# A change to a kernel

A Trainium2 kernel in Tile for eight cores. Each change is traced through the code before it is run; then its result is given, and at the end why.

## The inputs

From the reference program:

~~~python
kernel_name = 'mk_adaln_d1_jaxref_r4_ee8f5a'
_drawn_inputs = setup_float32
def setup_float32(seed: int=0):
    np.random.seed(seed)
    _w = jnp.asarray
    def _L0_attn_setup():
        import jax, jax.numpy as jnp
        import numpy as np
        DIM = 256
        HEADS = 16
        HEAD_DIM = DIM // HEADS
        SCALE = float(HEAD_DIM ** (-0.25))
        ROPE_BASE = 10000.0
        def apply_rope(x):
            B, N, H, D = x.shape
            half = D // 2
            inv_freq = 1.0 / ROPE_BASE ** (jnp.arange(half, dtype=jnp.float32) / half)
            freqs = jnp.arange(N, dtype=jnp.float32)[:, None] * inv_freq[None, :]
            cos = jnp.cos(freqs)[None, :, None, :].astype(x.dtype)
            sin = jnp.sin(freqs)[None, :, None, :].astype(x.dtype)
            x1, x2 = (x[..., :half], x[..., half:])
            return jnp.concatenate([x1 * cos - x2 * sin, x1 * sin + x2 * cos], axis=-1)
        key = jax.random.key(0)
        k1, k2, k3 = jax.random.split(key, 3)
        x = jax.random.normal(k1, (4, 1024, DIM), dtype=jnp.float32)
        w_qkv = jax.random.normal(k2, (DIM, 3 * DIM), dtype=jnp.float32) * 0.02
        w_out = jax.random.normal(k3, (DIM, DIM), dtype=jnp.float32) * 0.02
        return {'x': x, 'w_qkv': w_qkv, 'w_out': w_out}
    _L0_attn_in = _L0_attn_setup()
    def _L0_ffn_setup():
        import jax, jax.numpy as jnp
        import numpy as np
        B, S, D, H, E = (2, 512, 256, 1024, 8)
        key = jax.random.key(0)
        k0, k1, k2, k3 = jax.random.split(key, 4)
        x = jax.random.normal(k0, (B, S, D), dtype=jnp.float32)
        router_w = jax.random.normal(k1, (E, D), dtype=jnp.float32) * 0.02
        w1 = jax.random.normal(k2, (E, D, H), dtype=jnp.float32) * 0.02
        w2 = jax.random.normal(k3, (E, H, D), dtype=jnp.float32) * 0.02
        return {'x': x, 'router_w': router_w, 'w1': w1, 'w2': w2}
    _L0_ffn_in = _L0_ffn_setup()
    _L0_c = _w((lambda *s: np.random.randn(*s).astype(np.float32) * 0.05)(8, 256))
    _L0_wmod = _w((lambda *s: np.random.randn(*s).astype(np.float32) * 0.05)(256, 6 * 256) * 256 ** (-0.5))
    _d = {'L0_attn_x': _L0_attn_in['x'], 'L0_attn_w_qkv': _L0_attn_in['w_qkv'], 'L0_attn_w_out': _L0_attn_in['w_out'], 'L0_ffn_router_w': _L0_ffn_in['router_w'], 'L0_ffn_w1': _L0_ffn_in['w1'], 'L0_ffn_w2': _L0_ffn_in['w2'], 'L0_c': _L0_c, 'L0_wmod': _L0_wmod}
    _x0 = _d['L0_attn_x']
    _d['L0_attn_x'] = jax.random.normal(jax.random.fold_in(jax.random.key(0), 1), (8, 512, 256), dtype=_x0.dtype)
    del _x0
    return _d
def setup_float32(seed=0):
    import zlib
    import numpy as np
    out = dict(_drawn_inputs(seed))
    spreads = {}
    factors = {'L0_attn_w_qkv': 8.0,
     'L0_attn_w_out': 8.0,
     'L0_ffn_router_w': 3.299,
     'L0_ffn_w1': 2.946,
     'L0_ffn_w2': 2.867,
     'L0_c': 2.839,
     'L0_wmod': 2.832}
    for name, (base, spread) in spreads.items():
        noise = np.random.default_rng([zlib.crc32(name.encode()), seed]).standard_normal(out[name].shape)
        drawn = base * np.exp(spread * noise) if base else spread * noise
        out[name] = jnp.asarray(drawn.astype(out[name].dtype))
    for name, factor in factors.items():
        out[name] = (out[name] * factor).astype(out[name].dtype)
    return out
def setup_inputs():
    return {k: jnp.asarray(v).astype(jnp.bfloat16) for k, v in setup_float32(0).items()}
~~~

## The kernel

This version passes the check below.

~~~python
import contextlib
import numpy as np
import concourse.bass as bass
import concourse.tile as tile
from concourse import mybir
from concourse.kernels.custom_comms.operand import get_peer_info
from concourse.libnrt import PhysicalAddress, logical_to_physical_core_id
F32 = mybir.dt.float32
I32 = mybir.dt.int32
U32 = mybir.dt.uint32
BF16 = mybir.dt.bfloat16
ALU = mybir.AluOpType
ACT = mybir.ActivationFunctionType
AX = mybir.AxisListType
P = 128
NT = 4
H = 16
E = 8
CAP = 192
MESH = ("core_a", "core_b", "hbm")
ORDER = """
en0 si1 zs.0 si2 zs.1 zm.0 si3 zs.2 zl.0 si4 zm.1 zr.0 zm.2 sl mc0 zl.1 z.0 zr.1 mo0 zl.2 tp.0 z.1 zr.2 sr
ha.0 tp.1 hbv.0 z.2 qk.0 ha.1 zs.3 hb.1 tp.2 zm.3 v.0 qkb.0 hbv.2 qk.1 ha.2 zl.3 vc.0 tb.0 tva.0 t1.0 zr.3
qk.2 qkb.1 z.3 zz.0 tp.3 v.2 t1.1 tb.1 qkb.2 hbv.3 gp ex.0 t1.2 tb.2 vc.2 ha.3 rt v.1 em.0 rla.0 ta.2 qk.3
gsg vc.1 rc ta.1 ph.0 ga zz.2 qkb.3 kt.0 st.0 zz.1 qt.0 kea.0 ta.3 v.3 bd.0 koa.0 mc1 qcv.0 rla.2 tb.3 rl.1
S.0.0 gb ex.1 mo1 vi.0 wo1 mv.0.0 ma.0.1 ex.2 em.1 mg.0.1 S.0.1 ph.1 vc.3 av.0.0 em.2 wo0 ma.0.3 qt.1 ph.2
st.1 kt.1 ma.0.2 qcv.1 av.0.1 mg.0.3 rsc kea.1 kt.2 bd.1 vi.1 mg.0.2 koa.1 av.0.3 t1.3 st.2 kea.2 qt.2 zz.3
koa.2 S.1.1 bd.2 qc.2 av.0.2 rb mv.1.3 ma.1.2 vi.2 rla.3 dn.0 mg.1.2 S.1.0 dr.0 rr ob.0 ex.3 rb2 mv.1.1
ma.1.0 ot.0 av.1.2 av.1.3 em.3 oc.0 S.2.0 mg.1.0 ph.3 a.0 rbc mv.2.0 ma.2.1 kt.3 qt.3 xs.0 av.1.0 mg.2.1
koa.3 S.2.1 qcv.3 kea.3 av.1.1 xm.0 mv.2.2 ma.2.3 av.2.1 zt.0 xl.0 dn.1 mg.2.3 S.3.0 dr.1 xr.0 zc.0 ob.1
av.2.2 av.2.0 ma.3.0 nm.0 av.2.3 c2.0 ot.1 l.0 dn.2 ma.3.1 mg.3.0 dr.2 ob.2 oc.1 xcv.0 mg.3.1 S.3.1 lb.0 a.1
tx.0 ma.3.2 mv.3.3 ot.2 zt.1 xc.1 ty.0 ng.0 el.0 mg.3.2 oc.2 tm.0 xs.1 vi.3 av.3.0 zc.1 ts.0 av.3.1 xm.1
av.3.2 bg.0 z2.0 av.3.3 xl.1 pp.0 a.2 dn.3 xr.1 dr.3 zt.2 ob.3 xc.2 ps.0 nm.1 ot.3 xs.2 zc.2 l.1 oc.3 c2.1
pm.0.0 xm.2 z2.1 xl.2 a.3 lb.1 xr.2 tx.1 zt.3 ty.1 ng.1 el.1 xs.3 l.2 xm.3 zc.3 nm.2 tm.1 xl.3 ts.1 bg.1
xr.3 c2.2 l.3 gp1 w w z2.2 xc.3 gc1 lb.2 nm.3 tx.2 c2.3 ty.2 ng.2 el.2 pp.1 w w w w w tm.2 lb.3 ts.2 tx.3
bg.2 pp.2 w w w w w w ty.3 ng.3 el.3 ps.1 tm.3 ps.2 ts.3 pm.1.0 bg.3 pp.3 pm.2.0 ps.3 pm.3.0 z2.3
"""
def input_shard_spec():
    return {"L0_attn_x": (MESH, None, None), "L0_c": (MESH, None)}
def _consts():
    import ml_dtypes
    p = np.arange(P)
    cols = {}
    cols["ident"] = np.eye(P)
    cols["tri"] = (p[:, None] <= p[None, :]).astype(np.float32)
    cols["tris"] = (p[:, None] < p[None, :]).astype(np.float32)
    cols["ones"] = np.ones((P, P))
    cols["iota"] = np.broadcast_to(np.arange(CAP)[None, :], (P, CAP))
    bd = np.zeros((P, 8, 17))
    for h in range(8):
        bd[16 * h : 16 * h + 16, h, :] = 1
    cols["bd"] = bd.reshape(P, 136)
    inv = 1.0 / 10000.0 ** (np.arange(8, dtype=np.float32) / 8)
    fr = np.arange(512, dtype=np.float32)[:, None] * inv[None, :].astype(np.float32)
    co, si = 0.5 * np.cos(fr), 0.5 * np.sin(fr)
    cols["cos"] = np.concatenate([co, co], 1).reshape(NT, P, 16).transpose(1, 0, 2).reshape(P, 64)
    cols["sin"] = np.concatenate([-si, si], 1).reshape(NT, P, 16).transpose(1, 0, 2).reshape(P, 64)
    off, parts, o = {}, [], 0
    for k, v in cols.items():
        off[k] = (o, o + v.shape[1])
        o += v.shape[1]
        parts.append(v)
    cb = np.concatenate(parts, 1).astype(ml_dtypes.bfloat16)
    fcols = {
        "identf": np.eye(P),
        "me": ((p // 16) % 2 == 0).astype(np.float32)[:, None],
        "mo": ((p // 16) % 2 == 1).astype(np.float32)[:, None],
        "pio": p.astype(np.float32)[:, None],
        "pio2": (128 + p % 64).astype(np.float32)[:, None],
        "eps": np.full((P, 1), 1e-5),
    }
    foff, parts, o = {}, [], 0
    for k, v in fcols.items():
        foff[k] = (o, o + v.shape[1])
        o += v.shape[1]
        parts.append(v)
    cf = np.concatenate(parts, 1).astype(np.float32)
    return cb, off, cf, foff
def kernel(tc, ins, outs):
    nc = tc.nc
    x_d = ins["L0_attn_x"][0]
    c_d = ins["L0_c"]
    out_d = outs[0]
    cb_np, off, cf_np, foff = _consts()
    cb_d = nc.inline_tensor(cb_np, name="kconst_b")
    cf_d = nc.inline_tensor(cf_np, name="kconst_f")
    pcd = nc.dram_tensor("pcd", [2 * E, 512], BF16)
    with tc.sbuf_pool(name="w", bufs=1) as wp, tc.sbuf_pool(name="s", bufs=2) as sp:
        es, es2 = contextlib.ExitStack(), contextlib.ExitStack()
        fr = es.enter_context(tc.sbuf_pool(name="fr", bufs=1))
        fs = es.enter_context(tc.sbuf_pool(name="fs", bufs=2))
        xb = fr.tile([P, NT, 256], BF16, name="xb")
        nc.sync.dma_start(out=xb[:], in_=x_d.rearrange("(i p) d -> p i d", p=P))
        ccol = wp.tile([P, 2], BF16, name="ccol")
        nc.scalar.dma_start(out=ccol[:], in_=c_d[0, :].rearrange("(k p) -> p k", p=P))
        cb = wp.tile([P, cb_np.shape[1]], BF16, name="cb")
        nc.gpsimd.dma_start(out=cb[:], in_=cb_d[:, :])
        wm = fr.tile([P, 2, 1536], BF16, name="wm")
        wmv = ins["L0_wmod"].rearrange("(k p) n -> p k n", p=P)
        nc.sync.dma_start(out=wm[:, :, 0:512], in_=wmv[:, :, 0:512])
        wqkv = fr.tile([P, 2, 768], BF16, name="wqkv")
        nc.sync.dma_start(out=wqkv[:], in_=ins["L0_attn_w_qkv"].rearrange("(k p) n -> p k n", p=P))
        cf = wp.tile([P, cf_np.shape[1]], F32, name="cf")
        nc.gpsimd.dma_start(out=cf[:], in_=cf_d[:, :])
        nc.sync.dma_start(out=wm[:, :, 512:1536], in_=wmv[:, :, 512:1536])
        wo = fr.tile([P, 2, 256], BF16, name="wo")
        nc.sync.dma_start(out=wo[:], in_=ins["L0_attn_w_out"].rearrange("(k p) n -> p k n", p=P))
        rw = wp.tile([E, 256], BF16, name="rw")
        nc.sync.dma_start(out=rw[:], in_=ins["L0_ffn_router_w"][:, :])
        w1 = wp.tile([P, E, 2, 1024], BF16, name="w1")
        w2 = wp.tile([P, E, 8, 256], BF16, name="w2")
        for e in range(E):
            nc.sync.dma_start(out=w1[:, e], in_=ins["L0_ffn_w1"][e].rearrange("(k p) n -> p k n", p=P))
            nc.sync.dma_start(out=w2[:, e], in_=ins["L0_ffn_w2"][e].rearrange("(k p) n -> p k n", p=P))
        def C(n):
            return cb[:, off[n][0] : off[n][1]]
        def Fc(n):
            return cf[:, foff[n][0] : foff[n][1]]
        nc.scalar.preload_act_table_set("natural_log_exp_and_others")
        qT = fr.tile([P, 2, 512], BF16, name="qT")
        kE = fr.tile([P, 2, 512], BF16, name="kE")
        kO = fr.tile([P, 2, 512], BF16, name="kO")
        hT = fr.tile([P, 2, 512], BF16, name="hT")
        vx = [fr.tile([P, H, 17], BF16, name=f"vx{i}") for i in range(NT)]
        for i in range(NT):
            nc.gpsimd.memset(vx[i][:, :, 16:17], 1.0)
        eps = wp.tile([P, 1], F32, name="eps")
        nc.vector.memset(eps[:], 1e-5)
        x1 = wp.tile([P, NT, 256], F32, name="x1")
        z2b = wp.tile([P, NT, 256], BF16, name="z2b")
        onesf = fr.tile([P, P], F32, name="onesf")
        nc.gpsimd.memset(onesf[:], 1.0)
        mcol = wp.tile([P, 4, 2], F32, name="mcol")
        gB = wp.tile([P, 2, 256], F32, name="gB")
        wog = fr.tile([P, 2, 256], BF16, name="wog")
        mv1 = fr.tile([P, NT, 2], F32, name="mv1")
        mv2 = fr.tile([P, NT, 2], F32, name="mv2")
        rs1 = fr.tile([P, NT], F32, name="rs1")
        rs2 = fr.tile([P, NT], F32, name="rs2")
        lg = wp.tile([P, NT, E], F32, name="lg")
        mx = wp.tile([P, NT, 8], F32, name="mx")
        m2 = wp.tile([P, NT, 8], F32, name="m2")
        mk = wp.tile([P, NT, E], F32, name="mk")
        sel = wp.tile([P, NT, E], BF16, name="sel")
        big = wp.tile([P, NT, E], F32, name="big")
        pc = wp.tile([P, NT, 2 * E], F32, name="pc")
        pos, cw = pc[:, :, 0:E], pc[:, :, E : 2 * E]
        nc.vector.memset(m2[:], -3.0e38)
        rwT = wp.tile([P, 2, E], F32, name="rwT")
        rwS = wp.tile([P, 2, E], F32, name="rwS")
        rbias = wp.tile([P, 2, E], F32, name="rbias")
        neg = wp.tile([P, NT], F32, name="neg")
        el = wp.tile([P, NT, E], F32, name="el")
        zsum = wp.tile([P, NT], F32, name="zsum")
        Pm = wp.tile([P, NT, E, CAP], BF16, name="Pm")
        tt = {}
        def T(name, shape, dt, key):
            tt[key] = fr.tile(shape, dt, name=name + "_" + str(key[1]))
            return tt[key]
        with (
            tc.psum_pool(name="pmm", bufs=3) as pmm,
            tc.psum_pool(name="ptr", bufs=2) as ptr,
            tc.psum_pool(name="pS", bufs=2) as pS,
            tc.psum_pool(name="pst", bufs=1) as pst,
        ):
            st_ps = pst.tile([P, 2, 136], F32, name="st_ps")
            ops = {}
            def op(fn):
                ops[fn.__name__] = fn
                return fn
            V, A, G, M = nc.vector, nc.scalar, nc.gpsimd, nc.tensor
            sil = wp.tile([P, 2], F32, name="sil")
            silh = wp.tile([P, 2], BF16, name="silh")
            sill = wp.tile([P, 2], F32, name="sill")
            en = wp.tile([P, 2], F32, name="en")
            silR = fr.tile([P, 2, 2, P], BF16, name="silR")
            @op
            def en0():
                A.activation(out=en[:], in_=ccol[:], func=ACT.Exp, scale=-1.0)
            @op
            def si1():
                V.tensor_scalar(en[:], en[:], 1.0, None, ALU.add)
            @op
            def si2():
                V.reciprocal(en[:], en[:])
            @op
            def si3():
                V.tensor_tensor(sil[:], en[:], ccol[:], ALU.mult)
            @op
            def si4():
                V.tensor_copy(silh[:], sil[:])
            @op
            def sl():
                V.tensor_tensor(sill[:], sil[:], silh[:], ALU.subtract)
            @op
            def sr():
                for k in range(2):
                    A.activation(out=silR[:, 0, k, :], in_=C("ones"), func=ACT.Copy, scale=sil[:, k : k + 1])
                    A.activation(out=silR[:, 1, k, :], in_=C("ones"), func=ACT.Copy, scale=sill[:, k : k + 1])
            def mod_mm(pair):
                t = pmm.tile([P, 4], F32, name="mc_ps", tag="mm")
                tt["mc", pair] = t
                for vi in range(2):
                    v = (0, 1, 3, 4)[2 * pair + vi]
                    for dh in range(2):
                        for k in range(2):
                            M.matmul(
                                t[:, 2 * vi + dh : 2 * vi + dh + 1],
                                lhsT=wm[:, k, v * 256 + dh * P : v * 256 + dh * P + P],
                                rhs=silh[:, k : k + 1],
                                start=(k == 0),
                                stop=(k == 1),
                            )
            def mod_out(pair):
                t = tt["mc", pair]
                V.tensor_scalar(mcol[:, 2 * pair + 1], t[:, 2:4], 1.0, None, ALU.add)
                V.tensor_copy(mcol[:, 2 * pair], t[:, 0:2])
            for pair in range(2):
                ops[f"mc{pair}"] = lambda pair=pair: mod_mm(pair)
                ops[f"mo{pair}"] = lambda pair=pair: mod_out(pair)
            gab = fr.tile([P, 256], F32, name="gab")
            gs = fr.tile([P, 256], F32, name="gs")
            gc = wp.tile([P, 256], F32, name="gc")
            gs1 = wp.tile([P, 256], F32, name="gs1")
            gab1 = wp.tile([P, 256], F32, name="gab1")
            def gate_mm(gi, pool, tag):
                t = tt["g", gi] = pool.tile([P, 256], F32, name="g_ps", tag=tag)
                v = (2, 5)[gi]
                n = 0
                for hl in range(2):
                    for k in range(2):
                        M.matmul(
                            t[:],
                            lhsT=silR[:, hl, k, :],
                            rhs=wm[:, k, v * 256 : v * 256 + 256],
                            start=(n == 0),
                            stop=(n == 3),
                        )
                        n += 1
            @op
            def gp():
                gate_mm(0, pmm, "mm")
            @op
            def ga():
                A.activation(out=gab[:], in_=tt["g", 0][:], func=ACT.Abs, scale=2.0)
            @op
            def gsg():
                V.tensor_scalar(gs[:], tt["g", 0][:], 0.0, 0.5, ALU.is_ge, ALU.subtract)
            @op
            def gb():
                V.scalar_tensor_tensor(gB[:, 0], gab[:], 0.5, gs[:], ALU.max, ALU.mult)
            @op
            def gp1():
                gate_mm(1, pS, "S")
            @op
            def gc1():
                A.copy(gc[:], tt["g", 1][:])
                A.activation(out=gab1[:], in_=tt["g", 1][:], func=ACT.Abs, scale=2.0)
            def gate1():
                V.tensor_scalar(gs1[:], gc[:], 0.0, 0.5, ALU.is_ge, ALU.subtract)
                V.scalar_tensor_tensor(gB[:, 1], gab1[:], 0.5, gs1[:], ALU.max, ALU.mult)
            for k in range(2):
                ops[f"wo{k}"] = lambda k=k: G.tensor_tensor(wog[:, k], wo[:, k], gB[:, 0], ALU.mult)
            @op
            def rt():
                t = tt["r", 0] = ptr.tile([P, 2, E], BF16, name="r_ps", tag="tr")
                for k in range(2):
                    M.transpose(t[:, k, :], rw[:, k * P : k * P + P], C("ident")[0:E, 0:E])
            @op
            def rc():
                V.tensor_copy(rwT[:], tt["r", 0][:])
            @op
            def rsc():
                for k in range(2):
                    V.tensor_scalar(rwS[:, k], rwT[:, k], mcol[:, 3, k : k + 1], None, ALU.mult)
            @op
            def rb():
                t = tt["b", 0] = ptr.tile([1, 2, E], F32, name="b_ps", tag="tr")
                for k in range(2):
                    M.matmul(t[:, 0], lhsT=mcol[:, 2, k : k + 1], rhs=rwT[:, k], start=(k == 0), stop=(k == 1))
                for k in range(2):
                    M.matmul(t[:, 1], lhsT=onesf[:, 0:1], rhs=rwS[:, k], start=(k == 0), stop=(k == 1))
            brow = fr.tile([1, 2, E], F32, name="brow")
            @op
            def rr():
                V.tensor_copy(brow[:], tt["b", 0][:])
            @op
            def rb2():
                t = tt["b", 1] = ptr.tile([P, 2, E], F32, name="b2_ps", tag="tr")
                M.matmul(
                    t[:].rearrange("p a b -> p (a b)"),
                    lhsT=onesf[0:1, :],
                    rhs=brow[:].rearrange("p a b -> p (a b)"),
                    start=True,
                    stop=True,
                )
            @op
            def rbc():
                V.tensor_copy(rbias[:], tt["b", 1][:])
            def stats(key, i, src):
                t = T("bst" + key, [P, 6], F32, ("st" + key, i))
                V.bn_stats(t[:], src)
            def aggr(key, mv, i):
                V.bn_aggr(mv[:, i, :], tt["st" + key, i][:])
            def rstd1(key, mv, i):
                t = T("lnv" + key, [P, 1], F32, ("lnv" + key, i))
                A.activation(out=t[:], in_=mv[:, i, 1:2], func=ACT.Ln, bias=eps[:])
            def rstd2(key, rs, i):
                A.activation(out=rs[:, i : i + 1], in_=tt["lnv" + key, i][:], func=ACT.Exp, scale=-0.5)
            def tile_ops(i):
                tsl = slice(i * P, i * P + P)
                state = {"first": True, "left": 4}
                def zs():
                    stats("1", i, xb[:, i, :])
                def zm():
                    aggr("1", mv1, i)
                def zl():
                    rstd1("1", mv1, i)
                def zr():
                    rstd2("1", rs1, i)
                def z():
                    t = T("z1", [P, 256], BF16, ("z1", i))
                    V.tensor_scalar(t[:], xb[:, i, :], mv1[:, i, 0:1], rs1[:, i : i + 1], ALU.subtract, ALU.mult)
                def tp():
                    t = tt["tp", i] = ptr.tile([P, 2, P], BF16, name="t_ps", tag="tr")
                    for k in range(2):
                        M.transpose(t[:, k, :], tt["z1", i][:, k * P : k * P + P], C("ident"))
                def ha():
                    V.tensor_scalar(
                        hT[:, 0, tsl], tt["tp", i][:, 0, :], mcol[:, 1, 0:1], mcol[:, 0, 0:1], ALU.mult, ALU.add
                    )
                def haa():
                    A.activation(
                        out=hT[:, 0, tsl],
                        in_=tt["tp", i][:, 0, :],
                        func=ACT.Identity,
                        scale=mcol[:, 1, 0:1],
                        bias=mcol[:, 0, 0:1],
                    )
                def hbv():
                    V.tensor_scalar(
                        hT[:, 1, tsl], tt["tp", i][:, 1, :], mcol[:, 1, 1:2], mcol[:, 0, 1:2], ALU.mult, ALU.add
                    )
                def hb():
                    A.activation(
                        out=hT[:, 1, tsl],
                        in_=tt["tp", i][:, 1, :],
                        func=ACT.Identity,
                        scale=mcol[:, 1, 1:2],
                        bias=mcol[:, 0, 1:2],
                    )
                def qk():
                    t = tt["qk", i] = pmm.tile([P, 512], F32, name="qk_ps", tag="mm")
                    for k in range(2):
                        M.matmul(t[:], lhsT=hT[:, k, tsl], rhs=wqkv[:, k, 0:512], start=(k == 0), stop=(k == 1))
                def qkb():
                    t = T("qkb", [P, 32, 2, 8], BF16, ("qkb", i))
                    A.copy(t[:].rearrange("p a b c -> p (a b c)"), tt["qk", i][:])
                def v():
                    t = tt["v", i] = pmm.tile([P, 256], F32, name="v_ps", tag="mm")
                    for k in range(2):
                        M.matmul(t[:], lhsT=hT[:, k, tsl], rhs=wqkv[:, k, 512:768], start=(k == 0), stop=(k == 1))
                def vc():
                    A.copy(vx[i][:, :, 0:16], tt["v", i][:].rearrange("p (h d) -> p h d", d=16))
                def vcv():
                    V.tensor_copy(vx[i][:, :, 0:16], tt["v", i][:].rearrange("p (h d) -> p h d", d=16))
                def t1():
                    cosb = C("cos")[:, i * 16 : i * 16 + 16].unsqueeze(1).broadcast_to([P, 32, 16])
                    t = T("t1", [P, 32, 16], BF16, ("t1", i))
                    V.tensor_tensor(t[:], tt["qkb", i][:].rearrange("p a b c -> p a (b c)"), cosb, ALU.mult)
                def rot(hf, eng):
                    if ("t2", i) not in tt:
                        T("t2", [P, 32, 2, 8], BF16, ("t2", i))
                    sinb = C("sin")[:, i * 16 + 8 * hf : i * 16 + 8 * hf + 8].unsqueeze(1).broadcast_to([P, 32, 8])
                    eng.tensor_tensor(tt["t2", i][:, :, hf], tt["qkb", i][:, :, 1 - hf], sinb, ALU.mult)
                def ta():
                    rot(0, G)
                def tb():
                    rot(1, G)
                def tva():
                    rot(0, V)
                def tvb():
                    rot(1, V)
                def zz():
                    a = tt["t1", i][:].rearrange("p a b -> p (a b)")
                    V.tensor_tensor(a, a, tt["t2", i][:].rearrange("p a b c -> p (a b c)"), ALU.add)
                def ex():
                    t = T("ex", [P, 512], BF16, ("ex", i))
                    A.activation(out=t[:], in_=tt["t1", i][:].rearrange("p a b -> p (a b)"), func=ACT.Exp)
                def rl():
                    a = tt["t1", i][:].rearrange("p a b -> p (a b)")
                    V.tensor_scalar(tt["t2", i][:].rearrange("p a b c -> p (a b c)"), a, 0.0, None, ALU.max)
                def rla():
                    a = tt["t1", i][:].rearrange("p a b -> p (a b)")
                    A.activation(out=tt["t2", i][:].rearrange("p a b c -> p (a b c)"), in_=a, func=ACT.Relu)
                def em():
                    V.tensor_scalar(tt["ex", i][:], tt["ex", i][:], 1.0, None, ALU.min)
                def ph():
                    e = tt["ex", i]
                    V.tensor_tensor(e[:], e[:], tt["t2", i][:].rearrange("p a b c -> p (a b c)"), ALU.add)
                def st():
                    for half in range(2):
                        M.matmul(
                            st_ps[:, half, :],
                            lhsT=tt["ex", i][:, 256 + half * P : 256 + half * P + P],
                            rhs=vx[i][:, half * 8 : half * 8 + 8, :].rearrange("p a b -> p (a b)"),
                            start=(i == 0 and half == 0),
                            stop=(i == NT - 2),
                            skip_group_check=True,
                        )
                def bd():
                    t = T("bd", [P, 2, 136], BF16, ("bd", i))
                    V.tensor_tensor(t[:], st_ps[:], C("bd").unsqueeze(1).broadcast_to([P, 2, 136]), ALU.mult)
                def kt():
                    t = tt["k", i] = ptr.tile([P, 2, P], BF16, name="k_ps", tag="tr")
                    for k in range(2):
                        M.transpose(t[:, k, :], tt["ex", i][:, 256 + k * P : 256 + k * P + P], C("ident"))
                def qt():
                    t = tt["q", i] = ptr.tile([P, 2, P], BF16, name="q_ps", tag="tr")
                    for k in range(2):
                        M.transpose(t[:, k, :], tt["ex", i][:, k * P : k * P + P], C("ident"))
                def qc():
                    A.copy(qT[:, :, tsl], tt["q", i][:])
                def qcv():
                    V.tensor_copy(qT[:, :, tsl], tt["q", i][:])
                def ke():
                    V.tensor_scalar(kE[:, :, tsl], tt["k", i][:], Fc("me"), None, ALU.mult)
                def ko():
                    V.tensor_scalar(kO[:, :, tsl], tt["k", i][:], Fc("mo"), None, ALU.mult)
                def kea():
                    A.activation(out=kE[:, :, tsl], in_=tt["k", i][:], func=ACT.Copy, scale=Fc("me"))
                def koa():
                    A.activation(out=kO[:, :, tsl], in_=tt["k", i][:], func=ACT.Copy, scale=Fc("mo"))
                def S(h):
                    for j in (2 * h, 2 * h + 1):
                        tt["S", i, j] = pS.tile([P, 4, P], F32, name="S", tag="S")
                    for idx in range(4):
                        half, par = idx // 2, idx % 2
                        for j in (2 * h, 2 * h + 1):
                            M.matmul(
                                tt["S", i, j][:, idx, :],
                                lhsT=(kE, kO)[par][32 * j : 32 * j + 32, half, tsl],
                                rhs=qT[32 * j : 32 * j + 32, half, tsl],
                                start=True,
                                stop=True,
                            )
                def mv_(j):
                    sm = tt["sm", i, j] = fs.tile([P, 4, P], BF16, name="sm", bufs=10)
                    V.tensor_tensor(
                        sm[:], tt["S", i, j][:], C("tri").unsqueeze(1).broadcast_to([P, 4, P]), ALU.mult
                    )
                def ma(j):
                    sm = tt["sm", i, j] = fs.tile([P, 4, P], BF16, name="sm", bufs=10)
                    A.copy(sm[:], tt["S", i, j][:])
                def mg(j):
                    sm = tt["sm", i, j]
                    G.affine_select(
                        out=sm[:],
                        in_=sm[:],
                        pattern=[[0, 4], [1, P]],
                        compare_op=ALU.is_ge,
                        fill=0.0,
                        base=0,
                        channel_multiplier=-1,
                    )
                def vi():
                    t = tt["o", i] = pmm.tile([P, H, 17], F32, name="o_ps", tag="mm")
                    if i == 0:
                        return
                    for half in range(2):
                        M.matmul(
                            t[:, half * 8 : half * 8 + 8, :].rearrange("p a b -> p (a b)"),
                            lhsT=qT[:, half, tsl],
                            rhs=tt["bd", i - 1][:, half, :],
                            start=(half == 0),
                            stop=False,
                            skip_group_check=True,
                        )
                    state["first"] = False
                def av(j):
                    state["left"] -= 1
                    for idx in range(4):
                        half, par = idx // 2, idx % 2
                        h = half * 8 + 2 * j + par
                        M.matmul(
                            tt["o", i][:, h, :],
                            lhsT=tt["sm", i, j][:, idx, :],
                            rhs=vx[i][:, h, :],
                            start=state["first"],
                            stop=(state["left"] == 0 and idx == 3),
                            skip_group_check=True,
                        )
                        state["first"] = False
                def dn():
                    t = T("dn", [P, H], F32, ("dn", i))
                    V.tensor_scalar(t[:], tt["o", i][:, :, 16], 1e-6, None, ALU.max)
                def dr():
                    t = tt["dn", i]
                    V.reciprocal(t[:], t[:])
                def ob():
                    o = T("ob", [P, 256], BF16, ("ob", i))
                    V.tensor_tensor(
                        o[:].rearrange("p (h d) -> p h d", d=16),
                        tt["o", i][:, :, 0:16],
                        tt["dn", i][:].unsqueeze(2).broadcast_to([P, H, 16]),
                        ALU.mult,
                    )
                def ot():
                    t = tt["ot", i] = ptr.tile([P, 2, P], BF16, name="ot_ps", tag="tr")
                    for k in range(2):
                        M.transpose(t[:, k, :], tt["ob", i][:, k * P : k * P + P], C("ident"))
                def oc():
                    t = T("oT", [P, 2, P], BF16, ("oT", i))
                    A.copy(t[:], tt["ot", i][:])
                def ocv():
                    t = T("oT", [P, 2, P], BF16, ("oT", i))
                    V.tensor_copy(t[:], tt["ot", i][:])
                def a():
                    t = tt["a", i] = pmm.tile([P, 256], F32, name="a_ps", tag="mm")
                    M.matmul(t[:], lhsT=C("ident"), rhs=xb[:, i, :], start=True, stop=False)
                    for k in range(2):
                        M.matmul(t[:], lhsT=tt["oT", i][:, k, :], rhs=wog[:, k, :], start=False, stop=(k == 1))
                def xc():
                    A.copy(x1[:, i, :], tt["a", i][:])
                def xcv():
                    V.tensor_copy(x1[:, i, :], tt["a", i][:])
                def xs():
                    stats("2", i, tt["a", i][:])
                def xm():
                    aggr("2", mv2, i)
                def xl():
                    rstd1("2", mv2, i)
                def xr():
                    rstd2("2", rs2, i)
                def nm():
                    t = T("nm", [P, 1], F32, ("nm", i))
                    V.tensor_scalar(t[:], mv2[:, i, 0:1], rs2[:, i : i + 1], -1.0, ALU.mult, ALU.mult)
                def c2():
                    t = T("c2", [P, E], F32, ("c2", i))
                    V.scalar_tensor_tensor(t[:], rbias[:, 1], tt["nm", i][:], rbias[:, 0], ALU.mult, ALU.add)
                def z2():
                    V.tensor_scalar(
                        z2b[:, i], x1[:, i], mv2[:, i, 0:1], rs2[:, i : i + 1], ALU.subtract, ALU.mult
                    )
                def zt():
                    t = tt["zt", i] = ptr.tile([P, 2, P], F32, name="zt_ps", tag="tr")
                    for dh in range(2):
                        dsl = slice(dh * P, dh * P + P)
                        M.matmul(t[:, dh], lhsT=xb[:, i, dsl], rhs=C("ident"), start=True, stop=False)
                        for k in range(2):
                            M.matmul(
                                t[:, dh], lhsT=wog[:, k, dsl], rhs=tt["oT", i][:, k, :], start=False, stop=(k == 1)
                            )
                def zc():
                    t = T("zT", [P, 2, P], F32, ("zT", i))
                    A.copy(t[:], tt["zt", i][:])
                def zcv():
                    t = T("zT", [P, 2, P], F32, ("zT", i))
                    V.tensor_copy(t[:], tt["zt", i][:])
                def l():
                    t = tt["l", i] = pmm.tile([P, E], F32, name="l_ps", tag="mm")
                    for k in range(2):
                        M.matmul(t[:], lhsT=tt["zT", i][:, k], rhs=rwS[:, k], start=(k == 0), stop=(k == 1))
                def lb():
                    V.scalar_tensor_tensor(
                        lg[:, i], tt["l", i][:], rs2[:, i : i + 1], tt["c2", i][:], ALU.mult, ALU.add
                    )
                def tx():
                    V.max(mx[:, i], lg[:, i])
                def ng():
                    V.tensor_scalar(neg[:, i : i + 1], mx[:, i, 0:1], -1.0, None, ALU.mult)
                def el_():
                    A.activation(
                        out=el[:, i], in_=lg[:, i], func=ACT.Exp, bias=neg[:, i : i + 1], accum_out=zsum[:, i : i + 1]
                    )
                def ty():
                    V.tensor_copy(m2[:, i, 0:2], mx[:, i, 0:2])
                def tm():
                    V.match_replace(mk[:, i], m2[:, i], lg[:, i], 3.0e38)
                def ts():
                    V.tensor_scalar(sel[:, i], mk[:, i], 2.9e38, None, ALU.is_ge)
                def pp():
                    t = tt["pp", i] = pmm.tile([P, E], F32, name="pos_ps", tag="mm")
                    for j in range(i + 1):
                        M.matmul(
                            t[:],
                            lhsT=C("tris") if j == i else C("ones"),
                            rhs=sel[:, j],
                            start=(j == 0),
                            stop=(j == i),
                        )
                def bg():
                    V.tensor_scalar(big[:, i], sel[:, i], -1000.0, 1000.0, ALU.mult, ALU.add)
                def ps():
                    V.tensor_tensor(pos[:, i], tt["pp", i][:], big[:, i], ALU.add)
                def pm(e):
                    V.tensor_scalar(Pm[:, i, e, :], C("iota"), pos[:, i, e : e + 1], None, ALU.is_equal)
                one = dict(
                    zs=zs, zm=zm, zl=zl, zr=zr, z=z, tp=tp, ha=ha, haa=haa, hb=hb, hbv=hbv, qk=qk, qkb=qkb, v=v, vc=vc, vcv=vcv, rla=rla, ocv=ocv, zcv=zcv,
                    t1=t1, ta=ta, tb=tb, tva=tva, tvb=tvb, zz=zz, ex=ex, rl=rl, em=em, ph=ph, st=st, bd=bd, kt=kt, qt=qt,
                    qc=qc, qcv=qcv, ke=ke, kea=kea, ko=ko, koa=koa, vi=vi, dn=dn, dr=dr, ob=ob, ot=ot, oc=oc, a=a, xc=xc, xcv=xcv,
                    xs=xs, xm=xm, xl=xl, xr=xr, z2=z2, nm=nm, c2=c2, zt=zt, zc=zc, l=l, lb=lb, tx=tx, ty=ty, tm=tm, ts=ts,
                    pp=pp, bg=bg, ps=ps, ng=ng, el=el_,
                )
                for n, fn in one.items():
                    ops[f"{n}.{i}"] = fn
                for h in range(2):
                    ops[f"S.{i}.{h}"] = lambda h=h: S(h)
                for j in range(4):
                    for n, fn in (("mv", mv_), ("ma", ma), ("mg", mg), ("av", av)):
                        ops[f"{n}.{i}.{j}"] = lambda fn=fn, j=j: fn(j)
                for e in range(2):
                    ops[f"pm.{i}.{e}"] = lambda e=e: pm(e)
            for i in range(NT):
                tile_ops(i)
            def wm_():
                M.matmul(st_ps[:, 0, 0:P], lhsT=C("ident"), rhs=C("ones"), start=True, stop=True)
            ops["w"] = wm_
            es2.enter_context(
                tc.manual_schedule(
                    engines={
                        mybir.EngineType.PE,
                        mybir.EngineType.DVE,
                        mybir.EngineType.Activation,
                        mybir.EngineType.Pool,
                    }
                )
            )
            for name in ORDER.split():
                ops[name]()
        es.close()
        bp = es.enter_context(tc.sbuf_pool(name="bp", bufs=1, reuse_waits="tile"))
        posB = bp.tile([P, E, 512], BF16, name="posB")
        cwB = bp.tile([P, E, 512], BF16, name="cwB")
        posB2 = bp.tile([P, 4, 512], BF16, name="posB2")
        cwB2 = bp.tile([P, 4, 512], BF16, name="cwB2")
        mine = bp.tile([P, NT, 256], BF16, name="mine")
        every = [bp.tile([P, 7, 256], BF16, name=f"every{i}") for i in range(NT)]
        ysb = bp.tile([P, 12, 256], BF16, name="ysb")
        PT = bp.tile([P, 12, 512], BF16, name="PT")
        ss = wp.tile([P, NT], F32, name="ss")
        pcr = wp.tile([2 * E, 512], BF16, name="pcr")
        with (
            tc.psum_pool(name="py", bufs=2, reuse_waits="tile") as py,
            tc.psum_pool(name="ph", bufs=3, reuse_waits="tile") as ph,
            tc.psum_pool(name="pg", bufs=2, reuse_waits="tile") as pg,
            tc.psum_pool(name="px", bufs=1, reuse_waits="tile") as px,
            tc.sbuf_pool(name="ov", bufs=1, reuse_waits="tile") as ov,
        ):
            xes, hts = {}, {}
            def build_p(e):
                for i in range(NT):
                    V.tensor_scalar(Pm[:, i, e, :], C("iota"), pos[:, i, e : e + 1], None, ALU.is_equal)
            def gather(e):
                t = pg.tile([P, 2, CAP], F32, name="xe_ps")
                xes[e] = [t[:, 0], t[:, 1]]
                if e == 0:
                    u = px.tile([P, CAP], F32, name="xe0_ps", tag="x")
                    xes[e][1] = u[:]
                for i in range(NT):
                    for dh in range(2):
                        M.matmul(
                            xes[e][dh],
                            lhsT=z2b[:, i, dh * P : dh * P + P],
                            rhs=Pm[:, i, e],
                            start=(i == 0 and (dh == 0 or e == 0)),
                            stop=(i == NT - 1),
                            skip_group_check=True,
                        )
            def affine(e):
                src = xes[e]
                xe = xes[e] = sp.tile([P, 2, CAP], BF16, name="xe", bufs=3)
                for dh in range(2):
                    if dh == 1 and e == 0:
                        A.activation(
                            out=xe[:, dh],
                            in_=src[dh],
                            func=ACT.Identity,
                            scale=mcol[:, 3, dh : dh + 1],
                            bias=mcol[:, 2, dh : dh + 1],
                        )
                        continue
                    V.tensor_scalar(
                        xe[:, dh], src[dh], mcol[:, 3, dh : dh + 1], mcol[:, 2, dh : dh + 1], ALU.mult, ALU.add
                    )
            def up(e):
                ht = hts[e] = sp.tile([P, 8, CAP], BF16, name="ht", bufs=4)
                for mp in range(4):
                    h_ps = ph.tile([P, 2, CAP], F32, name="h_ps")
                    for mm in range(2):
                        m = mp * 2 + mm
                        for k in range(2):
                            M.matmul(
                                h_ps[:, mm],
                                lhsT=w1[:, e, k, m * P : m * P + P],
                                rhs=xes[e][:, k],
                                start=(k == 0),
                                stop=(k == 1),
                            )
                    A.activation(out=ht[:, 2 * mp : 2 * mp + 2], in_=h_ps[:], func=ACT.Gelu)
            def down(e):
                y_ps = py.tile([P, 256], F32, name="y_ps", tag="y")
                for m in range(8):
                    M.matmul(y_ps[:], lhsT=hts[e][:, m, 0:P], rhs=w2[:, e, m], start=(m == 0), stop=(m == 7))
                V.tensor_tensor(ysb[:, e], y_ps[:], gB[:, 1], ALU.mult)
            def down_pair(g):
                y2_ps = py.tile([P, 256], F32, name="y2_ps", tag="y")
                for m in range(8):
                    for hf in range(2):
                        M.matmul(
                            y2_ps[64 * hf : 64 * hf + 64, :],
                            lhsT=hts[2 * g + hf][:, m, P:CAP],
                            rhs=w2[:, 2 * g + hf, m],
                            start=(m == 0),
                            stop=(m == 7),
                        )
                V.tensor_tensor(ysb[:, 8 + g], y2_ps[:], gB[:, 1], ALU.mult)
            def place(s):
                pb, cbb, pio = (posB[:, s], cwB[:, s], "pio") if s < 8 else (posB2[:, s - 8], cwB2[:, s - 8], "pio2")
                V.scalar_tensor_tensor(PT[:, s], pb, Fc(pio), cbb, ALU.is_equal, ALU.mult)
            def rows():
                t = py.tile([2 * E, 512], F32, name="row_ps", tag="y")
                for i in range(NT):
                    M.transpose(t[:, i * P : i * P + P], pc[:, i], Fc("identf"))
                A.copy(pcr[:], t[:])
                nc.sync.dma_start(out=pcd[:, :], in_=pcr[:])
            def spread():
                for k, (main, pair) in enumerate(((posB, posB2), (cwB, cwB2))):
                    nc.sync.dma_start(
                        out=main[:].rearrange("p e t -> p (e t)"),
                        in_=pcd[k * E : k * E + E, :].flatten().partition_broadcast(P),
                    )
                    pv = pcd[k * E : k * E + E, :].rearrange("(g two) t -> two g t", two=2)
                    for hf in range(2):
                        G.dma_start(out=pair[64 * hf : 64 * hf + 64], in_=pv[hf].partition_broadcast(64))
            cnt = wp.tile([P, E], F32, name="cnt")
            kf = wp.tile([P, E], F32, name="kf")
            ks = wp.tile([P, 1], F32, name="ks")
            ki = wp.tile([P, 1], I32, name="ki")
            def count_overflow():
                t = px.tile([P, E], F32, name="cnt_ps", tag="x")
                for i in range(NT):
                    M.matmul(t[:], lhsT=C("ones"), rhs=sel[:, i], start=(i == 0), stop=(i == NT - 1))
                V.tensor_copy(cnt[:], t[:])
                V.tensor_scalar(kf[:], cnt[:], float(CAP), None, ALU.is_gt)
                V.scalar_tensor_tensor(kf[:], cnt[:], float(CAP + P), kf[:], ALU.is_gt, ALU.add)
                V.scalar_tensor_tensor(kf[:], cnt[:], float(CAP + 2 * P), kf[:], ALU.is_gt, ALU.add)
                V.tensor_reduce(ks[:], kf[:], AX.X, ALU.add)
                V.tensor_copy(ki[:], ks[:])
            def overflow():
                trips = nc.values_load(ki[0:1, 0:1], min_val=0, max_val=24)
                with tc.If(trips > 0):
                    left = ov.tile([P, E], F32, name="left")
                    V.tensor_scalar(left[:], cnt[:], float(CAP), None, ALU.subtract)
                    posx = ov.tile([P, NT, E], F32, name="posx")
                    V.tensor_scalar(posx[:], pos, float(CAP), None, ALU.subtract)
                    top = ov.tile([P, 8], F32, name="top")
                    idx = ov.tile([P, 8], U32, name="idx")
                    G1 = ov.tile([P, NT, P], BF16, name="G1")
                    G2 = ov.tile([P, NT, P], F32, name="G2")
                    GT = ov.tile([P, 512], BF16, name="GT")
                    xo = ov.tile([P, 2, P], BF16, name="xo")
                    ho = ov.tile([P, 8, P], BF16, name="ho")
                    yo = ov.tile([P, 256], BF16, name="yo")
                    with tc.For_i(0, trips):
                        V.max(top[:], left[:])
                        V.max_index(idx[:], top[:], left[:])
                        e = nc.values_load(idx[0:1, 0:1], min_val=0, max_val=E - 1)
                        one = bass.ds(e, 1)
                        for i in range(NT):
                            V.tensor_scalar(G1[:, i], C("iota")[:, 0:P], posx[:, i, one], None, ALU.is_equal)
                            V.tensor_scalar(
                                G2[:, i], C("iota")[:, 0:P], posx[:, i, one], cw[:, i, one], ALU.is_equal, ALU.mult
                            )
                        t = px.tile([P, 2, P], F32, name="xo_ps", tag="x")
                        for dh in range(2):
                            for i in range(NT):
                                M.matmul(
                                    t[:, dh],
                                    lhsT=z2b[:, i, dh * P : dh * P + P],
                                    rhs=G1[:, i],
                                    start=(i == 0),
                                    stop=(i == NT - 1),
                                )
                        for dh in range(2):
                            V.tensor_scalar(
                                xo[:, dh], t[:, dh], mcol[:, 3, dh : dh + 1], mcol[:, 2, dh : dh + 1], ALU.mult, ALU.add
                            )
                        for mp in range(4):
                            t = px.tile([P, 2, P], F32, name="ho_ps", tag="x")
                            for mm in range(2):
                                m = mp * 2 + mm
                                for k in range(2):
                                    M.matmul(
                                        t[:, mm],
                                        lhsT=w1[:, one, k, m * P : m * P + P].rearrange("p a b -> p (a b)"),
                                        rhs=xo[:, k],
                                        start=(k == 0),
                                        stop=(k == 1),
                                    )
                            A.activation(out=ho[:, 2 * mp : 2 * mp + 2], in_=t[:], func=ACT.Gelu)
                        t = px.tile([P, 256], F32, name="yo_ps", tag="x")
                        for m in range(8):
                            M.matmul(
                                t[:],
                                lhsT=ho[:, m],
                                rhs=w2[:, one, m].rearrange("p a b -> p (a b)"),
                                start=(m == 0),
                                stop=(m == 7),
                            )
                        V.tensor_tensor(yo[:], t[:], gB[:, 1], ALU.mult)
                        t = px.tile([P, 512], F32, name="gt_ps", tag="x")
                        for i in range(NT):
                            M.transpose(t[:, i * P : i * P + P], G2[:, i], Fc("identf"))
                        V.tensor_copy(GT[:], t[:])
                        for h in range(2):
                            t = px.tile([P, 2, 256], F32, name="ao_ps", tag="x")
                            for i in range(2):
                                M.matmul(
                                    t[:, i],
                                    lhsT=GT[:, (2 * h + i) * P : (2 * h + i + 1) * P],
                                    rhs=yo[:],
                                    start=True,
                                    stop=True,
                                )
                            V.tensor_tensor(x1[:, 2 * h : 2 * h + 2], x1[:, 2 * h : 2 * h + 2], t[:], ALU.add)
                        V.tensor_scalar(posx[:, :, one], posx[:, :, one], float(P), None, ALU.subtract)
                        V.tensor_scalar(left[:, one], left[:, one], float(P), None, ALU.subtract)
            A.preload_act_table_set("gelu_and_others")
            gather(0)
            build_p(1)
            affine(0)
            gather(1)
            up(0)
            V.tensor_tensor(cw, el[:], sel[:], ALU.mult)
            affine(1)
            V.tensor_reduce(ss[:], cw, AX.X, ALU.add)
            V.scalar_tensor_tensor(ss[:], zsum[:], 1e-9, ss[:], ALU.mult, ALU.add)
            V.reciprocal(ss[:], ss[:])
            V.tensor_tensor(cw, cw, ss[:].unsqueeze(2).broadcast_to([P, NT, E]), ALU.mult)
            build_p(2)
            up(1)
            gather(2)
            rows()
            gate1()
            affine(2)
            build_p(3)
            spread()
            for ev in every:
                G.memset(ev[:], 0.0)
            places = ([], [], [0], [1, 8], [2, 3], [9, 4, 5], [10, 6], [7, 11])
            for e in range(E):
                down(e)
                if e + 3 < E:
                    gather(e + 3)
                    affine(e + 3)
                if e + 2 < E:
                    up(e + 2)
                if e % 2 == 1:
                    down_pair(e // 2)
                for s in places[e]:
                    place(s)
                if e + 4 < E:
                    build_p(e + 4)
                if e == 1:
                    count_overflow()
                if e == 4:
                    overflow()
            for i in range(NT):
                acc = py.tile([P, 256], F32, name="acc", tag="y")
                slots = [0, 1, 2, 3, 4, 5, 6, 8, 9, 10, 7, 11]
                for s in slots:
                    M.matmul(
                        acc[:], lhsT=PT[:, s, i * P : i * P + P], rhs=ysb[:, s], start=(s == 0), stop=(s == 11)
                    )
                V.tensor_tensor(mine[:, i], acc[:], x1[:, i], ALU.add)
        es2.close()
        with tc.collective(replica_groups=[list(range(8))], shared_outs=[ev[:] for ev in every], sems=NT) as cc:
            for arm in tc.SwitchCoreId(engines=[mybir.EngineType.Pool]):
                rank = arm.logical % 8
                first = arm.logical - rank
                pas = [
                    PhysicalAddress.from_phys(
                        logical_to_physical_core_id(first + r, arm.node_id_4, trn_type="TRN2"), node_id=arm.node_id_4
                    )
                    for r in range(8)
                ]
                if rank == 0:
                    cc.wait_entry_barrier(synchronizes=[ev[:] for ev in every])
                    total = sum(bin(get_peer_info(pas[r], pas[0]).peer_dma_mask).count("1") for r in range(1, 8))
                    for i in range(NT):
                        cc.wait_inc(cc.sems[i], total, acquire=[every[i][:]])
                else:
                    peer = get_peer_info(arm.pa, pas[0])
                    for i in range(NT):
                        cc.remote_dma(
                            every[i][:, rank - 1],
                            mine[:, i],
                            remote_sem=cc.sems[i],
                            pid=peer.peer_pid,
                            routing_id=peer.peer_routing_id,
                            dma_engine_mask=peer.peer_dma_mask,
                        )
        for i in range(NT):
            rows = slice(i * P, i * P + P)
            nc.sync.dma_start(out=out_d[1:8, rows].rearrange("r p d -> p r d"), in_=every[i][:])
            nc.scalar.dma_start(out=out_d[0, rows], in_=mine[:, i])
        es.close()
~~~

## The check

Each version is built for the chip and then run in the instruction-level simulator with its race detector on. The run must end, and the outputs must be finite and agree with the reference within bounds. A version can fail by a data race, a semaphore race, a deadlock, NaN or inf, wrong values, a read of memory that it has not written, or a refusal by the build. The simulator fills memory that was never written with NaN and refuses most reads of bytes that still belong to an earlier tile. Tile gives a tile its slot at its first write; tiles of one tag take their slots in the order in which the code first writes them, while other ready work may be reordered; a deadlock over slots is found when the kernel is built. The race detector takes semaphore waits and drains, with what follows from them, as order. Queue order serves between TensorE's matmuls and transposes, except in the row-tile case below; on another engine it does not order a compute instruction's write after an earlier compute instruction's read, whatever the distance. It also counts as data races, when nothing orders them, two engines on one PSUM bank and 32-partition quadrant, reads included; two matmuls from different row tiles of one tiling mode into one bank and quadrant; and two Pool instructions in which different Q7 cores both read or both write the same 16 partitions, the cores being counted from each operand's start partition. A wait on an engine's compute instruction covers its earlier compute instructions. Most reads of SBUF or PSUM bytes last written under another tensor's name are refused, padding included.

## Change 1, to the kernel above

~~~diff
--- before.py
+++ after.py
@@ -715,7 +715,7 @@
                             stop=(m == 7),
                         )
                 V.tensor_tensor(ysb[:, 8 + g], y2_ps[:], gB[:, 1], ALU.mult)
-            def place(s):
+            def place(s, V=V):
                 pb, cbb, pio = (posB[:, s], cwB[:, s], "pio") if s < 8 else (posB2[:, s - 8], cwB2[:, s - 8], "pio2")
                 V.scalar_tensor_tensor(PT[:, s], pb, Fc(pio), cbb, ALU.is_equal, ALU.mult)
             def rows():
@@ -848,7 +848,9 @@
             spread()
             for ev in every:
                 G.memset(ev[:], 0.0)
-            places = ([], [], [0], [1, 8], [2, 3], [9, 4, 5], [10, 6], [7, 11])
+            for s in (8, 1, 9, 3, 10, 5, 11):
+                place(s, G)
+            places = ([], [], [], [0], [2], [4], [6, 7], [])
             for e in range(E):
                 down(e)
                 if e + 3 < E:
@@ -858,10 +860,10 @@
                     up(e + 2)
                 if e % 2 == 1:
                     down_pair(e // 2)
+                if e + 4 < E:
+                    build_p(e + 4)
                 for s in places[e]:
                     place(s)
-                if e + 4 < E:
-                    build_p(e + 4)
                 if e == 1:
                     count_overflow()
                 if e == 4:
~~~

### Trace

1. The diff by hunk.
 - `def place(s, V=V)`: the engine of the one `scalar_tensor_tensor` in `place` becomes a parameter. It touches PT, posB/cwB or posB2/cwB2, and cf columns "pio"/"pio2".
 - After the `every` memsets, seven calls `place(s, G)` for s = 8, 1, 9, 3, 10, 5, 11. `places` shrinks to 0, 2, 4, 6 and 7, at e = 3, 4, 5, 6, 6.
 - `build_p(e + 4)` moves ahead of the `place` loop. It touches Pm and pos. No PSUM tile, tag, shape or explicit semaphore changes.

2. Names. `V, A, G, M = nc.vector, ...` is assigned in `kernel` before `def place`, so the default binds to the Vector engine. `place(s)` keeps that engine and `place(s, G)` takes Pool. The body looks up the parameter, so the instruction does move.

3. Coverage of PT. Pool writes {8, 1, 9, 3, 10, 5, 11} and Vector writes {0, 2, 4, 6, 7}. The union is 0 to 11 with no repeat. The last matmuls read `PT[:, s, i * P : i * P + P]` for all twelve, so no slot stays unwritten. Calls at e = 3 to 6 precede that loop.

4. Legal memory for Pool? For s = 8: output `PT[:, 8]` is [128, 512] bf16 in SBUF; `posB2[:, 0]` and `cwB2[:, 0]` are [128, 512] bf16 in SBUF; `Fc("pio2")` is [128, 1] fp32 in cf. For s = 11 the index is 3, inside the 4 entries. No operand is PSUM, which the Trainium skill's PSUM page forbids to GpSimd. Whether the builder accepts this opcode with is_equal and mult on Pool is not settled: the kernel's compute instructions on Pool are `tensor_tensor`, `affine_select` and `memset` only, and the Trainium skill does not say. It remains a residual build risk.

5. Are the sources landed? `spread()` is called first: sync DMAs fill posB and cwB; Pool DMAs fill posB2[0:64], posB2[64:128] and the same of cwB2. Pool's s = 8 reads both halves, s = 1 reads posB. These are tracked tile reads, so each gets a completion wait. Being on the queue that issued the DMA would not suffice, but the dependency supplies the wait. The constants in cf were loaded long before.

6. Does Pool's manual order create a cycle? Pool now has: four DMA issues, four memsets, seven places, then the overflow load and branch, then the collective. The first DMA waits for pcd, written from pcr, which ACT copies after PE's transposes of `pc`. Those need cw from Vector, issued before `rows()`. None needs a later Pool operation. At e = 4 Pool reaches the `ki` load after its places; ki comes from Vector at e = 1. Vector's place(0) at e = 3 waits for the sync DMAs, not for Pool's places. Final PE matmuls wait on PT. No edge points back; the branch may only start later.

7. Does PT reuse bytes of `fr` that somebody still accesses? Its first write is now Pool's slot 8, while Vector's slot 0 is a disjoint write, perhaps without a slot wait of its own. Vector's place(0) waits for the posB and cwB DMAs. Those follow pcd, then ACT's pcr copy, then the row transposes on PE. Earlier PE and ACT accesses to `fr` are covered by the waits. Pool's `fr` and `fs` work (wog, rot, mg and the memsets of `vx` and `onesf`) fed PE matmuls before `rows()`, and Vector's own earlier work feeds `pc`: z2.3 is in ORDER, read by gather before rows. So old accesses are ordered before either engine's first PT write.

8. Do Pool and Vector race? Slots are 512 bf16 = 1024 bytes per partition: slot 1 is bytes 1024 to 2047, slot 0 bytes 0 to 1023, slot 2 from 2048. Writes do not overlap, and posB, cwB and cf are only read by both. The shared SBUF port is a lock that costs time, by the Trainium skill's SBUF page.

9. Q7 cores across Pool instructions? Every new operand starts at partition 0 and spans 128, as do the `every` memsets. Core k therefore works on partitions 16k to 16k+15 in each, and no different core meets another's share. The pair fills starting at 64 are DMAs with waits.

10. The moved `build_p`. At e = 0 it builds Pm for expert 4 with `places[0]` empty. At e = 3 it builds expert 7, then place(0) writes PT. Pm and PT are distinct, and gather(7) at e = 4 comes after. At e >= 4 there is no build. Overflow changes only posx, left and x1, so placing 4, 6, 7 after it reads unchanged posB and cwB.

11. Values. Positions used in a match are integers to 191, exact in bf16; unselected ones lie near 1000 and match nothing. The comparison yields 1 or 0 times a bf16 weight, the same on either engine. Finite and equal results follow.

12. Weighing. The riskiest new access is Pool's read of posB2 and write into reused bytes; the tracked DMA wait and the chain through `rows()` close it. What remains is the possible refusal of the opcode on Pool. The forecast is that the version passes.

Verdict before the run: it passes the check (chance of passing: 68 in 100).

### Result

The version was refused by the build.

~~~text
ValueError: I-1032: Engine Pool is invalid for TensorScalarPtr instruction. Must be DVE. A scalar_tensor_tensor runs only on the Vector engine (DVE), and the compiler refuses the program. Use nc.vector.scalar_tensor_tensor
~~~

## Trying a fix

Step 4 named it: the opcode's acceptance on Pool. I-1032 rejects TensorScalarPtr there, namely `V.scalar_tensor_tensor` once `place(s, G)` binds `V` to Pool. The seven Pool slots need accepted instructions: a Vector `tensor_scalar` compare, as in `build_p`, then a Pool `tensor_tensor` multiply, as in `wo0`.

~~~diff
--- before.py
+++ after.py
@@ -716,7 +716,11 @@
                         )
                 V.tensor_tensor(ysb[:, 8 + g], y2_ps[:], gB[:, 1], ALU.mult)
-            def place(s, V=V):
+            def place(s, eng=V):
                 pb, cbb, pio = (posB[:, s], cwB[:, s], "pio") if s < 8 else (posB2[:, s - 8], cwB2[:, s - 8], "pio2")
-                V.scalar_tensor_tensor(PT[:, s], pb, Fc(pio), cbb, ALU.is_equal, ALU.mult)
+                if eng is V:
+                    V.scalar_tensor_tensor(PT[:, s], pb, Fc(pio), cbb, ALU.is_equal, ALU.mult)
+                    return
+                V.tensor_scalar(PT[:, s], pb, Fc(pio), None, ALU.is_equal)
+                eng.tensor_tensor(PT[:, s], PT[:, s], cbb, ALU.mult)
             def rows():
                 t = py.tile([2 * E, 512], F32, name="row_ps", tag="y")
~~~

No `scalar_tensor_tensor` reaches Pool any more, and both replacement forms already build elsewhere in the kernel. The new risk is the in-place handover: Pool reads what Vector wrote to the same `PT` slot, a tracked dependency with a wait. Vector's seven compares wait for `spread()`, whose sources need only earlier Vector work, so no cycle forms. The 0 or 1 mask times a bf16 weight is exact, and no memory is added. A pass is expected. Chance of passing: 90 in 100.

The patched version passed the check.

The run confirms that the build takes the Vector compare and the Pool multiply, and that the check finds no race or wrong value; the patched version was not run on a chip. The patch cures the fault. It gives up part of the move: the compares of the seven slots stay on Vector, ahead of `down(0)`, where they wait for the DMAs of `spread()` that fill posB and posB2. Vector still issues twelve instructions for the twelve slots, as before the change; only the seven multiplies are on Pool.

## Why change 1 failed

A `scalar_tensor_tensor` runs only on the Vector engine; the rule comes from the build's message. Before the change the call in `place` was legal because `V` there was `nc.vector`. The first Pool call, slot 8, is already enough for the refusal, so operands, order and values never come into play.

On a chip. The build refuses this version, so no program exists and nothing reaches a chip.

The trace in hindsight. Step 4 reached the deciding place and left it open: "Whether the builder accepts this opcode with is_equal and mult on Pool is not settled". It had tested memory space and shapes, but not whether the engine has the instruction. Step 12 then forecast a pass over a doubt that would hit the first Pool call on every schedule. The code gave a hint: every `scalar_tensor_tensor` in the kernel is called on `V`, while `G` issues only `tensor_tensor`, `affine_select`, `memset` and DMAs. That is evidence, not proof.

Step 10 is right that slot 4, placed at e = 5, and slots 6 and 7, placed at e = 6, come after `overflow()`. Its "changes only posx, left and x1" leaves out the scratch tiles that the overflow code also writes, such as `top`, `idx`, `G1` and `yo`; posB and cwB are still untouched. Step 11 says "the same on either engine", which supposes an instruction that Pool does not have. The counts of step 3 hold, and the patched version keeps that split of the slots for the final write.

To carry over. When an engine becomes a parameter or an instruction moves to another engine, check first that the target engine has that exact instruction; `scalar_tensor_tensor` is Vector only. An open doubt about it outweighs closed checks of order and memory.
